# A change to a kernel

A Trainium2 kernel in Tile for eight cores. Each change is traced through the code before it is run; then its result is given, and at the end why.

## The inputs

From the reference program:

~~~python
kernel_name = 'mk_decoder_preln_d1_seqx_r8_404d3a'
~~~

The reference program's inputs, by name, type and shape, before any split over the cores:

~~~text
x: bfloat16 [4, 256, 256]
ctx_2048: bfloat16 [4, 256, 256]
L0_attn_w_qkv: bfloat16 [768, 256]
L0_attn_w_o: bfloat16 [256, 256]
L0_ffn_w1: bfloat16 [1024, 256]
L0_ffn_b1: bfloat16 [1024]
L0_ffn_w2: bfloat16 [256, 1024]
L0_ffn_b2: bfloat16 [256]
~~~

## The kernel

This version passes the check below. Lines that stand in the diff are not repeated here, as marked.

~~~python
import numpy as np
import ml_dtypes
from concourse import mybir
import concourse.bass as bass
from concourse.libnrt import PhysicalAddress, get_dma_mask_from_physical, logical_to_physical_core_id
A = mybir.AluOpType
F = mybir.ActivationFunctionType
# ... lines 8 to 16 stand in the diff
        "ctx_2048": (("core_a", "core_b"), None, None),
    }
def kernel(tc, ins, outs):
    nc = tc.nc
    V, S, T, G, SP = nc.vector, nc.scalar, nc.tensor, nc.gpsimd, nc.sync
    x, ctx = ins["x"], ins["ctx_2048"]
# ... lines 23 to 281 stand in the diff
~~~

## The check

Each version is built for the chip and then run in the instruction-level simulator with its race detector on. The run must end, and the outputs must be finite and agree with the reference within bounds. A version can fail by a data race, a semaphore race, a deadlock, NaN or inf, wrong values, a read of memory that it has not written, or a refusal by the build. The simulator fills memory that was never written with NaN and refuses most reads of bytes that still belong to an earlier tile. Tile gives a tile its slot at its first write; tiles of one tag take their slots in the order in which the code first writes them, while other ready work may be reordered; a deadlock over slots is found when the kernel is built.

## Change 1, to the kernel above

~~~diff
--- before.py
+++ after.py
@@ -8,9 +8,13 @@
 X = mybir.AxisListType.X
 f32 = mybir.dt.float32
 bf = mybir.dt.bfloat16
+i32 = mybir.dt.int32
 ET = mybir.EngineType
 MAGIC = 12582912.0
 NEG = -1.0e9
+SC32 = float(1.0 / np.sqrt(np.float32(32.0)))
+RLO, RHI = 1.0e-20, 1.0e25
+SAFE_BITS = int(np.float32(128 * 24).view(np.int32))
 def input_shard_spec():
     return {
         "x": (("core_a", "core_b"), None, None),
@@ -23,259 +27,477 @@
     wqkv, wo = ins["L0_attn_w_qkv"], ins["L0_attn_w_o"]
     w1, b1, w2, b2 = ins["L0_ffn_w1"], ins["L0_ffn_b1"], ins["L0_ffn_w2"], ins["L0_ffn_b2"]
     out = outs[0]
-    ident_d = nc.inline_tensor(np.eye(128, dtype=ml_dtypes.bfloat16), name="ident_d")
+    id_np = np.zeros((128, 160), np.float32)
+    id_np[:, 0:128] = np.eye(128)
+    id_np[np.arange(128), 128 + np.arange(128) % 32] = 1.0
+    id_d = nc.inline_tensor(id_np.astype(ml_dtypes.bfloat16), name="id_d")
+    cn = np.zeros((2, 128, 256), np.float32)
     mb_np = np.zeros((2, 128, 256), np.float32)
     for h in range(2):
         for p in range(128):
-            row = 64 * (p // 32) + 32 * h + p % 32
-            mb_np[h, p, row + 1:] = NEG
+            mb_np[h, p, 64 * (p // 32) + 32 * h + p % 32 + 1:] = NEG
+            for s in range(2):
+                cn[h, p, 128 * s + 64 * s + 32 * h + p % 32 + 1:128 * s + 128] = NEG
+    cn_d = nc.inline_tensor(cn.astype(ml_dtypes.bfloat16), name="cn_d")
     mask_d = nc.inline_tensor(mb_np, name="mask_d")
-    pm_np = np.zeros((128, 2), np.float32)
-    for p in range(128):
-        pm_np[p, (p // 16) % 2] = 1.0
-    pm_d = nc.inline_tensor(pm_np, name="pm_d")
     with (
         tc.tile_pool(name="c", bufs=1) as cp,
         tc.tile_pool(name="w", bufs=2) as wp,
-        tc.tile_pool(name="ps", bufs=4, space=bass.MemoryType.PSUM) as ps,
+        tc.tile_pool(name="pb", bufs=1, space=bass.MemoryType.PSUM) as pb,
         tc.tile_pool(name="pt", bufs=2, space=bass.MemoryType.PSUM) as pt,
-        tc.tile_pool(name="pa", bufs=1, space=bass.MemoryType.PSUM) as pa,
     ):
-        hid = SP.partition_id() % 2
-        hv = V.partition_id() % 2
-        xa = cp.tile([128, 2, 256], bf, name="xa")
-        SP.dma_start(out=xa[:], in_=x[0, :, :].rearrange("(t p) d -> p t d", p=128))
-        wq = cp.tile([128, 6, 256], bf, name="wq")
-        S.dma_start(out=wq[:], in_=wqkv[:, :].rearrange("(t p) d -> p t d", p=128))
-        ident = cp.tile([128, 128], bf, name="ident")
-        SP.dma_start(out=ident[:], in_=ident_d[:, :])
-        pm = cp.tile([128, 2], f32, name="pm")
-        SP.dma_start(out=pm[:], in_=pm_d[:, :])
-        xo = cp.tile([128, 256], bf, name="xo")
-        cx = cp.tile([128, 256], bf, name="cx")
-        for j in range(4):
-            SP.dma_start(out=xo[32 * j:32 * j + 32, :], in_=x[0, bass.ds(hid * 32 + 64 * j, 32), :])
-            SP.dma_start(out=cx[32 * j:32 * j + 32, :], in_=ctx[0, bass.ds(hid * 32 + 64 * j, 32), :])
-        maskb = cp.tile([128, 256], f32, name="maskb")
-        SP.dma_start(out=maskb[:], in_=mask_d[bass.ds(hid, 1), :, :].rearrange("o p k -> (o p) k"))
-        wot = cp.tile([128, 2, 256], bf, name="wot")
-        S.dma_start(out=wot[:], in_=wo[:, :].rearrange("(t p) d -> p t d", p=128))
-        w1t = cp.tile([128, 8, 256], bf, name="w1t")
-        S.dma_start(out=w1t[:], in_=w1[:, :].rearrange("(t p) d -> p t d", p=128))
-        w2t = cp.tile([128, 2, 1024], bf, name="w2t")
-        S.dma_start(out=w2t[:], in_=w2[:, :].rearrange("(t p) d -> p t d", p=128))
-        b1b = cp.tile([128, 1024], bf, name="b1b")
-        SP.dma_start(out=b1b[:], in_=b1[:].unsqueeze(0).broadcast_to((128, 1024)))
-        b2b = cp.tile([128, 256], bf, name="b2b")
-        SP.dma_start(out=b2b[:], in_=b2[:].unsqueeze(0).broadcast_to((128, 256)))
-        ones = cp.tile([128, 128], f32, name="ones")
-        V.memset(ones[:], 1.0)
-        nhalf = cp.tile([128, 1], f32, name="nhalf")
-        V.memset(nhalf[:], -0.5)
-        gath = cp.tile([128, 8, 256], bf, name="gath")
-        G.memset(gath[:], 0.0)
-        def transp(dst3, srcs, evac):
-            n = len(srcs)
-            p = pt.tile([128, 8, 128], bf, tag="pt", name="ptt")
-            for i, s in enumerate(srcs):
-                T.transpose(p[:, i, :], s, ident[:])
-            evac(dst3, p[:, :n, :])
+        def bank(tag, name):
+            return pb.tile([128, 512], f32, tag=tag, name=name)
+        def tbank(tag, name):
+            return pb.tile([128, 8, 128], bf, tag=tag, name=name)
         cpv = lambda d, s: V.tensor_copy(d, s)
         cps = lambda d, s: S.activation(d, s, F.Copy)
         sgn = lambda d, s: S.activation(d, s, F.Sign)
-        wqT = cp.tile([128, 2, 6, 128], bf, name="wqT")
-        for dt in range(2):
-            transp(wqT[:, dt, :, :], [wq[:, t, 128 * dt:128 * dt + 128] for t in range(6)], cpv if dt else cps)
-        woT = cp.tile([128, 2, 2, 128], bf, name="woT")
-        transp(woT[:].rearrange("p a b c -> p (a b) c"),
-               [wot[:, t, 128 * dt:128 * dt + 128] for dt in range(2) for t in range(2)], cpv)
-        w1T = cp.tile([128, 2, 8, 128], bf, name="w1T")
-        for dt in range(2):
-            transp(w1T[:, dt, :, :], [w1t[:, t, 128 * dt:128 * dt + 128] for t in range(8)], sgn)
-        w2T = cp.tile([128, 8, 2, 128], bf, name="w2T")
-        for hh in range(2):
-            transp(w2T[:, 4 * hh:4 * hh + 4, :, :].rearrange("p a b c -> p (a b) c"),
-                   [w2t[:, t, 128 * o:128 * o + 128] for o in range(4 * hh, 4 * hh + 4) for t in range(2)], sgn)
-        cxT = cp.tile([128, 2, 128], bf, name="cxT")
-        transp(cxT[:], [cx[:, 128 * nb:128 * nb + 128] for nb in range(2)], cpv)
-        wsum = cp.tile([128, 2], f32, name="wsum")
-        V.tensor_reduce(wsum[:, 0:1], w1t[:].rearrange("p a b -> p (a b)"), X, A.add, apply_absolute_value=True)
-        V.tensor_reduce(wsum[:, 1:2], w2t[:].rearrange("p a b -> p (a b)"), X, A.add, apply_absolute_value=True)
-        pw = pa.tile([128, 2], f32, tag="pa", name="pw")
-        T.matmul(pw[:], ones[:], wsum[:], start=True, stop=True)
-        wmean = cp.tile([128, 2], f32, name="wmean")
-        V.tensor_scalar(wmean[:], pw[:], 1.0 / (1024 * 256), 1.0 / 127.0, A.mult, A.mult)
-        def rpow(dst, src, eps):
-            t = wp.tile([128, 1], f32, tag="rp", name="rp")
-            V.tensor_scalar(t[:], src, eps, None, A.add)
-            G.tensor_tensor(dst, t[:], nhalf[:], A.pow)
-        def ln(dst, src):
-            st = wp.tile([128, 6], f32, tag="st", name="st")
-            mv = wp.tile([128, 2], f32, tag="mv", name="mv")
-            r = wp.tile([128, 1], f32, tag="r", name="r")
-            V.bn_stats(st[:], src)
-            V.bn_aggr(mv[:], st[:])
-            rpow(r[:], mv[:, 1:2], 1e-5)
-            V.tensor_scalar(dst, src, mv[:, 0:1], r[:], A.subtract, A.mult)
-        xn = cp.tile([128, 2, 256], bf, name="xn")
-        for t in range(2):
-            ln(xn[:, t, :], xa[:, t, :])
-        xnT = cp.tile([128, 2, 256], bf, name="xnT")
-        transp(xnT[:].rearrange("p a (b c) -> p (a b) c", b=2),
-               [xn[:, t, 128 * dt:128 * dt + 128] for dt in range(2) for t in range(2)], cpv)
-        KT = cp.tile([128, 2, 256], bf, name="KT")
-        QTz = cp.tile([128, 2, 2, 128], bf, name="QTz")
-        Vs = cp.tile([128, 2, 256], bf, name="Vs")
-        for et in range(2):
-            pk = ps.tile([128, 512], f32, tag="ps", name="pk")
+        gd = nc.dram_tensor("gd", (4, 256, 256), bf)
+        mine = cp.tile([128, 256], bf, name="mine")
+        with tc.manual_schedule():
+            warm = cp.tile([128, 512], bf, name="warm")
+            V.memset(warm[:], 0.0)
+            nhalf = cp.tile([128, 2], f32, name="nhalf")
+            V.memset(nhalf[:], -0.5)
+            dum = cp.tile([128, 1], f32, name="dum")
+            xa = cp.tile([128, 2, 256], bf, name="xa")
+            SP.dma_start(out=xa[:], in_=x[0, :, :].rearrange("(t p) d -> p t d", p=128))
+            wq = cp.tile([128, 6, 256], bf, name="wq")
+            S.dma_start(out=wq[:, 0:4, :], in_=wqkv[0:512, :].rearrange("(t p) d -> p t d", p=128))
+            idt = cp.tile([128, 160], bf, name="idt")
+            SP.dma_start(out=idt[:], in_=id_d[:, :])
+            S.dma_start(out=wq[:, 4:6, :], in_=wqkv[512:768, :].rearrange("(t p) d -> p t d", p=128))
+            ident = idt[:, 0:128]
+            S.activation(dum[:], nhalf[:, 0:1], F.Exp)
+            hv = V.partition_id() % 2
+            hid = SP.partition_id() % 2
+            cst = cp.tile([128, 256], bf, name="cst")
+            SP.dma_start(out=cst[:], in_=cn_d[bass.ds(hid, 1), :, :].rearrange("o p k -> (o p) k"))
+            xo = cp.tile([128, 256], bf, name="xo")
+            cx = cp.tile([128, 256], bf, name="cx")
+            for t, s in ((xo, x), (cx, ctx)):
+                src = s[0, :, :].rearrange("(j h r) d -> h j r d", h=2, r=32)[bass.ds(hid, 1)]
+                SP.dma_start(out=t[:], in_=src.rearrange("o j r d -> (o j) r d"))
+            wot = cp.tile([128, 2, 256], bf, name="wot")
+            SP.dma_start(out=wot[:], in_=wo[:, :].rearrange("(t p) d -> p t d", p=128))
+            w1t = cp.tile([128, 8, 256], bf, name="w1t")
+            SP.dma_start(out=w1t[:], in_=w1[:, :].rearrange("(t p) d -> p t d", p=128))
+            w2t = cp.tile([128, 2, 1024], bf, name="w2t")
+            SP.dma_start(out=w2t[:], in_=w2[:, :].rearrange("(t p) d -> p t d", p=128))
+            b1r = cp.tile([2, 1024], bf, name="b1r")
+            SP.dma_start(out=b1r[:], in_=b1[:].unsqueeze(0).broadcast_to((2, 1024)))
+            b2b = cp.tile([128, 256], bf, name="b2b")
+            SP.dma_start(out=b2b[:], in_=b2[:].unsqueeze(0).broadcast_to((128, 256)))
+            maskb = cp.tile([128, 256], f32, name="maskb")
+            SP.dma_start(out=maskb[:], in_=mask_d[bass.ds(hid, 1), :, :].rearrange("o p k -> (o p) k"))
+            wqTz = cp.tile([128, 2, 2, 2, 128], bf, name="wqTz")
+            V.memset(wqTz[:], 0.0)
+            ones = cp.tile([128, 128], f32, name="ones")
+            V.memset(ones[:], 1.0)
+            oneb = cp.tile([128, 1], bf, name="oneb")
+            V.memset(oneb[:], 1.0)
+            Vs = cp.tile([128, 2, 16, 17], bf, name="Vs")
+            V.memset(Vs[:, :, :, 16:17], 1.0)
+            cxT = cp.tile([128, 2, 4, 33], bf, name="cxT")
+            V.memset(cxT[:, :, :, 32:33], 1.0)
+            E2 = cp.tile([128, 4, 2, 2, 128], bf, name="E2")
+            V.memset(E2[:, :, :, :, 0:64], 0.0)
+            pw0 = bank("mm", "pw0")
+            for i in range(7):
+                T.matmul(pw0[:], warm[:, 0:128], warm[:], start=True, stop=True)
+            st1 = cp.tile([128, 2, 6], f32, name="st1")
+            mv1 = cp.tile([128, 2, 2], f32, name="mv1")
+            rr = cp.tile([128, 2], f32, name="rr1")
+            for t in range(2):
+                V.bn_stats(st1[:, t, :], xa[:, t, :])
+                V.bn_aggr(mv1[:, t, :], st1[:, t, :])
+            def rsq(dst, var, eps):
+                n = dst.shape[1]
+                ve = wp.tile([128, 2], f32, tag="ve", name="ve")
+                V.tensor_scalar(ve[:, 0:n], var, eps, None, A.add)
+                G.tensor_tensor(dst, ve[:, 0:n], nhalf[:, 0:n], A.pow)
+            rsq(rr[:], mv1[:, :, 1], 1e-5)
+            wqT = cp.tile([128, 2, 4, 128], bf, name="wqT")
+            pkq = pt.tile([128, 8, 128], bf, tag="pt", name="pkq")
+            for i in (2, 3, 0, 1):
+                for dt in range(2):
+                    T.transpose(pkq[:, 4 * dt + i, :], wq[:, i, 128 * dt:128 * dt + 128], ident)
+            pkq4 = pkq[:].rearrange("p (d e) c -> p d e c", d=2)
+            cps(wqT[:, :, 0:2, :], pkq4[:, :, 2:4, :])
+            for par in range(2):
+                V.tensor_copy(wqTz[:, :, par, :, :].rearrange("p d e (a b c) -> p d (e a) b c", b=2, c=16)[:, :, :, par, :],
+                              pkq4[:, :, 0:2, :].rearrange("p d e (a b c) -> p d (e a) b c", b=2, c=16)[:, :, :, par, :])
+            xn = cp.tile([128, 2, 256], bf, name="xn")
+            for t in range(2):
+                V.tensor_scalar(xn[:, t, :], xa[:, t, :], mv1[:, t, 0:1], rr[:, t:t + 1], A.subtract, A.mult)
+            pvw = pt.tile([128, 8, 128], bf, tag="pt", name="pvw")
+            for i in range(2):
+                for dt in range(2):
+                    T.transpose(pvw[:, 2 * dt + i, :], wq[:, 4 + i, 128 * dt:128 * dt + 128], ident)
+            cps(wqT[:, :, 2:4, :], pvw[:, 0:4, :].rearrange("p (d e) c -> p d e c", d=2))
+            pxn = tbank("s3", "pxn")
+            for t in range(2):
+                for dt in range(2):
+                    T.transpose(pxn[:, 2 * dt + t, :], xn[:, t, 128 * dt:128 * dt + 128], ident)
+            xnT = cp.tile([128, 2, 256], bf, name="xnT")
+            xnTo = cp.tile([128, 2, 128], bf, name="xnTo")
+            V.tensor_copy(xnT[:].rearrange("p a b -> p (a b)"), pxn[:, 0:4, :].rearrange("p a b -> p (a b)"))
+            V.tensor_copy(xnTo[:].rearrange("p a (o j r) -> p (a j) o r", o=1, r=32),
+                          pxn[:, 0:4, :].rearrange("p a (j t r) -> p (a j) t r", t=2, r=32)[:, :, bass.ds(hv, 1), :])
+            KT = cp.tile([128, 2, 256], bf, name="KT")
+            QTz = cp.tile([128, 2, 2, 128], bf, name="QTz")
+            pk, pq, pv = bank("s0", "pk"), bank("s1", "pq"), bank("s2", "pv")
+            for et in range(2):
+                for dt in range(2):
+                    T.matmul(pk[:, 256 * et:256 * et + 256], wqT[:, dt, et, :], xnT[:, dt, :], start=dt == 0, stop=dt == 1)
+                cps(KT[:, et, :], pk[:, 256 * et:256 * et + 256])
+            for et in range(2):
+                for par in range(2):
+                    c0 = 256 * et + 128 * par
+                    for dt in range(2):
+                        T.matmul(pq[:, c0:c0 + 128], wqTz[:, dt, par, et, :], xnTo[:, dt, :], start=dt == 0, stop=dt == 1)
+                cpv(QTz[:, et, :, :].rearrange("p a b -> p (a b)"), pq[:, 256 * et:256 * et + 256])
+            E1 = cp.tile([128, 4, 2, 2, 128], bf, name="E1")
+            i32b = idt[:, 128:160].unsqueeze(1).broadcast_to((128, 4, 32))
+            def scores1(p):
+                r0 = 32 * p
+                sc = bank("s%d" % p, "sc1")
+                for et in range(2):
+                    T.matmul(sc[:, 256 * et:256 * et + 256], KT[r0:r0 + 32, et, 0:128],
+                             QTz[r0:r0 + 32, et, :, :].rearrange("p a b -> p (a b)"), start=et == 0, stop=False)
+                for s in range(2):
+                    T.matmul(sc[:].rearrange("p (h j r) -> p h j r", h=4, r=32)[:, :, s, :],
+                             cst[r0:r0 + 32, 128 * s:128 * s + 128], i32b[r0:r0 + 32], start=False, stop=s == 1)
+                return sc
+            def exps1(p, sc):
+                S.activation(E1[:, p, :, :, :].rearrange("p a b c -> p (a b c)"), sc[:], F.Exp, scale=0.25)
+            def scores2(p):
+                r0 = 32 * p
+                sc = bank("s%d" % p, "sc2")
+                for et in range(2):
+                    T.matmul(sc[:, 128 * et:128 * et + 128], KT[r0:r0 + 32, et, 128:256],
+                             QTz[r0:r0 + 32, et, :, 64:128], start=et == 0, stop=False)
+                for s in range(2):
+                    T.matmul(sc[:, 0:256].rearrange("p (h j r) -> p h j r", h=4, r=32)[:, :, s, :],
+                             cst[r0:r0 + 32, 128 * s:128 * s + 128], i32b[r0:r0 + 32], start=False, stop=s == 1)
+                return sc
+            def exps2(p, sc):
+                S.activation(E2[:, p, :, :, 64:128].rearrange("p a b c -> p (a b) c"),
+                             sc[:, 0:256].rearrange("p (a c) -> p a c", c=64), F.Exp, scale=0.25)
+            pav = bank("mm", "pav")
+            av = pav[:, 0:272].rearrange("p (h d) -> p h d", d=17)
+            def avs(p):
+                for et in range(2):
+                    for par in range(2):
+                        h = et * 8 + p * 2 + par
+                        T.matmul(av[:, h, :], E1[:, p, et, par, :], Vs[:, 0, h, :], start=True, stop=False)
+                        T.matmul(av[:, h, :], E2[:, p, et, par, :], Vs[:, 1, h, :], start=False, stop=True)
+            sc = scores1(3)
+            exps1(3, sc)
+            sc = scores1(0)
+            exps1(0, sc)
+            for kt in range(2):
+                for dt in range(2):
+                    T.matmul(pv[:, 256 * kt:256 * kt + 256], xnT[:, dt, 128 * kt:128 * kt + 128],
+                             wqT[:, dt, 2:4, :].rearrange("p a b -> p (a b)"), start=dt == 0, stop=dt == 1)
+            for kt in range(2):
+                V.tensor_copy(Vs[:, kt, :, 0:16], pv[:, 256 * kt:256 * kt + 256].rearrange("p (h d) -> p h d", h=16))
+            sc = scores1(1)
+            exps1(1, sc)
+            sc = scores2(3)
+            exps2(3, sc)
+            sc = scores2(0)
+            exps2(0, sc)
+            avs(3)
+            sc = scores2(1)
+            exps2(1, sc)
+            avs(0)
+            sc = scores1(2)
+            exps1(2, sc)
+            po = bank("po", "po")
+            T.matmul(po[:, 0:256], ident, xo[:], start=True, stop=False)
+            woT = cp.tile([128, 2, 2, 128], bf, name="woT")
+            pwo = pt.tile([128, 8, 128], bf, tag="pt", name="pwo")
             for dt in range(2):
-                T.matmul(pk[:, 0:256], wqT[:, dt, 2 + et, :], xnT[:, dt, :], start=dt == 0, stop=dt == 1)
-            S.activation(KT[:, et, :], pk[:, 0:256], F.Copy)
-            pq = ps.tile([128, 512], f32, tag="ps", name="pq")
+                for t in range(2):
+                    T.transpose(pwo[:, 2 * dt + t, :], wot[:, t, 128 * dt:128 * dt + 128], ident)
+            for nb in range(2):
+                T.transpose(pwo[:, 4 + nb, :], cx[:, 128 * nb:128 * nb + 128], ident)
+            cpv(woT[:].rearrange("p a b c -> p (a b c)"), pwo[:, 0:4, :].rearrange("p a b -> p (a b)"))
+            cpv(cxT[:, :, :, 0:32], pwo[:, 4:6, :].rearrange("p n (g c) -> p n g c", g=4))
+            wsum = cp.tile([128, 8], f32, name="wsum")
+            for i in range(4):
+                V.tensor_reduce(wsum[:, i:i + 1], w1t[:, 2 * i:2 * i + 2, :].rearrange("p a b -> p (a b)"), X, A.add,
+                                apply_absolute_value=True)
+            avs(1)
+            sc = scores2(2)
+            exps2(2, sc)
+            w1T = cp.tile([128, 2, 8, 128], bf, name="w1T")
+            pw1 = []
             for dt in range(2):
-                T.matmul(pq[:, 0:256], wqT[:, dt, et, :], xnT[:, dt, :], start=dt == 0, stop=dt == 1)
-            own = pq[:, 0:256].rearrange("p (j t r) -> p t j r", t=2, r=32)[:, bass.ds(hv, 1), :, :]
-            for par in range(2):
-                V.tensor_scalar(QTz[:, par, et, :].rearrange("p (o j r) -> p o j r", o=1, j=4), own, pm[:, par:par + 1], None, A.mult)
-            pv = ps.tile([128, 512], f32, tag="ps", name="pv")
+                p = pt.tile([128, 8, 128], bf, tag="pt", name="pw1")
+                for t in range(8):
+                    T.transpose(p[:, t, :], w1t[:, t, 128 * dt:128 * dt + 128], ident)
+                pw1.append(p)
+                if dt == 0:
+                    avs(2)
             for dt in range(2):
-                T.matmul(pv[:, 0:256], xnT[:, dt, 128 * et:128 * et + 128],
-                         wqT[:, dt, 4:6, :].rearrange("p a b -> p (a b)"), start=dt == 0, stop=dt == 1)
-            V.tensor_copy(Vs[:, et, :], pv[:, 0:256])
-        cxa = cp.tile([128, 256], bf, name="cxa")
-        for h in range(16):
-            et, p, par = h // 8, (h % 8) // 2, h % 2
-            r0 = 32 * p
-            sc = ps.tile([128, 512], f32, tag="ps", name="sc")
-            T.matmul(sc[:, 0:256], QTz[r0:r0 + 32, par, et, :], KT[r0:r0 + 32, et, :], start=True, stop=True)
-            sm = wp.tile([128, 256], f32, tag="sm", name="sm")
-            V.scalar_tensor_tensor(sm[:], sc[:, 0:256], 0.25, maskb[:], A.mult, A.add)
-            nm = wp.tile([128, 1], f32, tag="nm", name="nm")
-            V.tensor_reduce(nm[:], sm[:], X, A.max, negate=True)
-            e = wp.tile([128, 256], bf, tag="e", name="e")
-            su = wp.tile([128, 1], f32, tag="su", name="su")
-            S.activation(e[:], sm[:], F.Exp, bias=nm[:], accum_out=su[:])
-            rc = wp.tile([128, 1], f32, tag="rc", name="rc")
-            V.reciprocal(rc[:], su[:])
-            eT = wp.tile([128, 2, 128], bf, tag="eT", name="eT")
-            transp(eT[:], [e[:, 0:128], e[:, 128:256]], cpv)
-            o = ps.tile([128, 512], f32, tag="ps", name="o")
-            for kt in range(2):
-                T.matmul(o[:, 0:16], eT[:, kt, :], Vs[:, kt, 16 * h:16 * h + 16], start=kt == 0, stop=kt == 1)
-            V.tensor_scalar(cxa[:, 16 * h:16 * h + 16], o[:, 0:16], rc[:], None, A.mult)
-        cxaT = cp.tile([128, 2, 128], bf, name="cxaT")
-        transp(cxaT[:], [cxa[:, 0:128], cxa[:, 128:256]], cpv)
-        po = ps.tile([128, 512], f32, tag="ps", name="po")
-        for dt in range(2):
-            T.matmul(po[:, 0:256], cxaT[:, dt, :], woT[:, dt, :, :].rearrange("p a b -> p (a b)"), start=dt == 0, stop=dt == 1)
-        x1 = cp.tile([128, 256], f32, name="x1")
-        V.tensor_tensor(x1[:], po[:, 0:256], xo[:], A.add)
-        z = cp.tile([128, 256], bf, name="z")
-        ln(z[:], x1[:])
-        xr = pa.tile([128, 256], f32, tag="xr", name="xr")
-        sc32 = float(1.0 / np.sqrt(np.float32(32.0)))
-        for g in range(4):
-            r0 = 32 * g
-            for mb in range(2):
-                sc = ps.tile([128, 512], f32, tag="ps", name="sc")
-                T.matmul(sc[:, 0:256], z[r0:r0 + 32, 128 * mb:128 * mb + 128], cx[r0:r0 + 32, :], start=True, stop=True)
+                sgn(w1T[:, dt, :, :], pw1[dt][:])
+            rc = cp.tile([128, 24], f32, name="rc")
+            V.reciprocal(rc[:, 0:16], av[:, :, 16])
+            cxa = cp.tile([128, 256], bf, name="cxa")
+            V.tensor_tensor(cxa[:].rearrange("p (h d) -> p h d", d=16), av[:, :, 0:16],
+                            rc[:, 0:16].unsqueeze(2).broadcast_to((128, 16, 16)), A.mult)
+            cxaT = cp.tile([128, 2, 128], bf, name="cxaT")
+            def oproj(po, stop):
+                for dt in range(2):
+                    T.matmul(po[:, 0:256], cxaT[:, dt, :], woT[:, dt, :, :].rearrange("p a b -> p (a b)"), start=False,
+                             stop=stop and dt == 1)
+            def cxat():
+                p = tbank("s0", "pcx")
+                for dt in range(2):
+                    T.transpose(p[:, dt, :], cxa[:, 128 * dt:128 * dt + 128], ident)
+                cpv(cxaT[:].rearrange("p a b -> p (a b)"), p[:, 0:2, :].rearrange("p a b -> p (a b)"))
+            z = cp.tile([128, 256], bf, name="z")
+            mvz = cp.tile([128, 2], f32, name="mvz")
+            def ln2(po):
+                st = wp.tile([128, 6], f32, tag="st", name="st")
+                r = wp.tile([128, 1], f32, tag="r", name="r")
+                V.bn_stats(st[:], po[:, 0:256])
+                V.bn_aggr(mvz[:], st[:])
+                rsq(r[:], mvz[:, 1:2], 1e-5)
+                V.tensor_scalar(z[:], po[:, 0:256], mvz[:, 0:1], r[:], A.subtract, A.mult)
+            cxat()
+            oproj(po, True)
+            ln2(po)
+            EX = cp.tile([128, 4, 2, 256], bf, name="EX")
+            prx = bank("mm", "prx")
+            rx = prx[:, 0:264].rearrange("p (m g c) -> p m g c", m=2, g=4)
+            scx = []
+            for g in (1, 2, 3, 0):
+                r0 = 32 * g
+                sc = bank("s%d" % g, "scx")
+                for nb in range(2):
+                    T.matmul(sc[:, 256 * nb:256 * nb + 256], cx[r0:r0 + 32, 128 * nb:128 * nb + 128], z[r0:r0 + 32, :],
+                             start=True, stop=True)
+                scx.append((g, sc))
+            px = bank("po", "px")
+            T.matmul(px[:, 0:256], ident, xo[:], start=True, stop=False)
+            oproj(px, False)
+            for g, sc in scx:
+                S.activation(EX[:, g, :, :].rearrange("p a b -> p (a b)"), sc[:], F.Exp, scale=SC32)
+                for mb in range(2):
+                    for nb in range(2):
+                        T.matmul(rx[:, mb, g, :], EX[:, g, nb, 128 * mb:128 * mb + 128], cxT[:, nb, g, :],
+                                 start=nb == 0, stop=nb == 1)
+            S.activation(dum[:], EX[:, 0, 1, 255:256], F.Gelu)
+            for i in range(4):
+                V.tensor_reduce(wsum[:, 4 + i:5 + i], w2t[:, i // 2, 512 * (i % 2):512 * (i % 2) + 512], X, A.add,
+                                apply_absolute_value=True)
+            V.reciprocal(rc[:, 16:24].rearrange("p (m g) -> p m g", m=2), rx[:, :, :, 32])
+            xr = cp.tile([128, 2, 4, 32], bf, name="xr")
+            V.tensor_tensor(xr[:], rx[:, :, :, 0:32],
+                            rc[:, 16:24].rearrange("p (m g) -> p m g", m=2).unsqueeze(3).broadcast_to((128, 2, 4, 32)), A.mult)
+            def xadd(po):
+                for mb in range(2):
+                    T.matmul(po[:, 256:257], xr[:, mb, :, :].rearrange("p g c -> p (g c)"), oneb[:], start=False, stop=False)
+                for mb in range(2):
+                    T.matmul(po[:, 128 * mb:128 * mb + 128], xr[:, mb, :, :].rearrange("p g c -> p (g c)"), ident,
+                             start=False, stop=mb == 1)
+            xadd(px)
+            cl = cp.tile([128, 24], f32, name="cl")
+            eq = cp.tile([128, 24], bf, name="eq")
+            G.tensor_scalar(cl[:], rc[:], RLO, RHI, A.max, A.min)
+            w2T = cp.tile([128, 8, 2, 128], bf, name="w2T")
+            for hh in range(2):
+                p = pt.tile([128, 8, 128], bf, tag="pt", name="pw2")
+                for o in range(4):
+                    for t in range(2):
+                        T.transpose(p[:, 2 * o + t, :], w2t[:, t, 128 * (4 * hh + o):128 * (4 * hh + o) + 128], ident)
+                sgn(w2T[:, 4 * hh:4 * hh + 4, :, :].rearrange("p a b c -> p (a b) c"), p[:])
+            wm2 = cp.tile([128, 8], f32, name="wm2")
+            wmean = cp.tile([128, 2], f32, name="wmean")
+            rvs = []
+            def side():
+                V.tensor_tensor(eq[:], cl[:], rc[:], A.is_equal)
+                pw = bank("s3", "pw")
+                T.matmul(pw[:, 0:8], ones[:], wsum[:], start=True, stop=True)
+                T.matmul(pw[0:1, 8:32], oneb[:], eq[:], start=True, stop=True)
+                V.tensor_reduce(wm2[:, 0:2], pw[:, 0:8].rearrange("p (a b) -> p a b", a=2), X, A.add)
+                V.tensor_scalar(wmean[:], wm2[:, 0:2], 1.0 / (1024 * 256), 1.0 / 127.0, A.mult, A.mult)
+                fl0 = cp.tile([1, 24], f32, name="fl0")
+                fl = cp.tile([1, 1], f32, name="fl")
+                S.activation(fl0[:], pw[0:1, 8:32], F.Copy, accum_out=fl[:])
+                return fl
+            def ffn(po, first):
+                m2 = wp.tile([128, 1], f32, tag="m2", name="m2")
+                V.scalar_tensor_tensor(m2[:], po[:, 256:257], 1.0 / 256, mvz[:, 0:1], A.mult, A.add)
+                xc = wp.tile([128, 256], f32, tag="xc", name="xc")
+                V.tensor_scalar(xc[:], po[:, 0:256], m2[:], None, A.subtract)
+                am = wp.tile([128, 1], f32, tag="am", name="am")
+                V.tensor_reduce(am[:], xc[:], X, A.max, apply_absolute_value=True)
+                m = wp.tile([128, 1], f32, tag="m", name="m")
+                V.tensor_scalar(m[:], am[:], float(1e-5 * 16 * np.sqrt(1e-11)), 1.0 / 127.0, A.max, A.mult)
+                st = wp.tile([128, 6], f32, tag="st", name="st")
+                mv = wp.tile([128, 2], f32, tag="mv", name="mv")
+                r = wp.tile([128, 1], f32, tag="qr", name="qr")
+                V.reciprocal(r[:], m[:])
+                t = wp.tile([128, 256], f32, tag="qt", name="qt")
+                V.tensor_scalar(t[:], xc[:], r[:], MAGIC, A.mult, A.add)
+                xq = wp.tile([128, 256], bf, tag="xq", name="xq")
+                V.tensor_scalar(xq[:], t[:], MAGIC, None, A.subtract)
+                V.bn_stats(st[:], xc[:])
+                V.bn_aggr(mv[:], st[:])
+                v1 = wp.tile([128, 1], f32, tag="v1", name="v1")
+                V.tensor_scalar(v1[:], mv[:, 1:2], 256.0 * (1.0 + 1e-6), 256.0 * 1e-11, A.mult, A.add)
+                g1 = wp.tile([128, 1], f32, tag="g1", name="g1")
+                G.tensor_tensor(g1[:], v1[:], nhalf[:, 0:1], A.pow)
+                p = pt.tile([128, 8, 128], bf, tag="pt", name="pxq")
+                for dt in range(2):
+                    T.transpose(p[:, dt, :], xq[:, 128 * dt:128 * dt + 128], ident)
+                xqT = wp.tile([128, 2, 128], bf, tag="xqT", name="xqT")
+                cpv(xqT[:].rearrange("p a b -> p (a b)"), p[:, 0:2, :].rearrange("p a b -> p (a b)"))
+                fl = side() if first else None
+                a1 = wp.tile([128, 1], f32, tag="a1", name="a1")
+                V.tensor_scalar(a1[:], am[:], g1[:], 1e-5, A.mult, A.max)
+                V.tensor_tensor(a1[:], a1[:], wmean[:, 0:1], A.mult)
+                ia = wp.tile([128, 1], f32, tag="ia", name="ia")
+                V.reciprocal(ia[:], a1[:])
+                hl = wp.tile([128, 2], bf, tag="hl", name="hl")
+                V.tensor_copy(hl[:, 0:1], ia[:])
+                V.tensor_tensor(hl[:, 1:2], ia[:], hl[:, 0:1], A.subtract)
+                hlT = wp.tile([2, 128], bf, tag="hlT", name="hlT")
+                hh = wp.tile([128, 1024], f32, tag="hh", name="hh")
+                hsq = wp.tile([128, 1024], bf, tag="hsq", name="hsq")
+                ssq = wp.tile([128, 1], f32, tag="ssq", name="ssq")
+                ams = wp.tile([128, 4], f32, tag="ams", name="ams")
+                phs = []
+                for c in range(2):
+                    ph = bank("s%d" % c, "ph")
+                    for dt in range(2):
+                        T.matmul(ph[:], xqT[:, dt, :], w1T[:, dt, 4 * c:4 * c + 4, :].rearrange("p a b -> p (a b)"),
+                                 start=dt == 0, stop=False)
+                    if c == 0:
+                        T.transpose(p[0:2, 2, :], hl[:], ident)
+                        cpv(hlT[:], p[0:2, 2, :])
+                    phs.append(ph)
+                for c in range(2):
+                    T.matmul(phs[c][:], hlT[:], b1r[:, 512 * c:512 * c + 512], start=False, stop=True)
+                if first:
+                    rvs.append(nc.values_load(fl[:].bitcast(i32), engines=(ET.PE, ET.Activation, ET.DVE, ET.Pool),
+                                              skip_runtime_bounds_check_because="any bit pattern is only compared with a constant"))
+                for c in range(4):
+                    S.activation(hh[:, 256 * c:256 * c + 256], phs[c // 2][:, 256 * (c % 2):256 * (c % 2) + 256], F.Gelu, scale=a1[:])
+                    V.tensor_reduce(ams[:, c:c + 1], hh[:, 256 * c:256 * c + 256], X, A.max, apply_absolute_value=True)
+                xb = wp.tile([128, 256], f32, tag="xb", name="xb")
+                am2 = wp.tile([128, 1], f32, tag="am2", name="am2")
+                V.tensor_reduce(am2[:], ams[:], X, A.max)
+                m = wp.tile([128, 1], f32, tag="m", name="m")
+                V.tensor_scalar(m[:], am2[:], float(1e-5 * 32 * 1e-3), 1.0 / 127.0, A.max, A.mult)
+                r = wp.tile([128, 1], f32, tag="qr", name="qr")
+                V.reciprocal(r[:], m[:])
+                t = wp.tile([128, 1024], f32, tag="qt2", name="qt2")
+                hq = wp.tile([128, 1024], bf, tag="hq", name="hq")
+                NV = 640
+                V.tensor_scalar(t[:, 0:NV], hh[:, 0:NV], r[:], MAGIC, A.mult, A.add)
+                S.activation(t[:, NV:1024], hh[:, NV:1024], F.Copy, scale=r[:], bias=MAGIC)
+                V.tensor_scalar(hq[:, 0:NV], t[:, 0:NV], MAGIC, None, A.subtract)
+                S.activation(hq[:, NV:1024], t[:, NV:1024], F.Copy, bias=-MAGIC)
+                hqT = wp.tile([128, 8, 128], bf, tag="hqT", name="hqT")
+                p = pt.tile([128, 8, 128], bf, tag="pt", name="phq")
+                py = bank("s2", "py")
+                for i in range(8):
+                    T.transpose(p[:, i, :], hq[:, 128 * i:128 * i + 128], ident)
+                cpv(hqT[:, 0:5, :].rearrange("p a b -> p (a b)"), p[:, 0:5, :].rearrange("p a b -> p (a b)"))
+                cps(hqT[:, 5:8, :].rearrange("p a b -> p (a b)"), p[:, 5:8, :].rearrange("p a b -> p (a b)"))
+                S.activation(hsq[:], hh[:], F.Square, accum_out=ssq[:])
+                for o in range(8):
+                    T.matmul(py[:, 0:256], hqT[:, o, :], w2T[:, o, :, :].rearrange("p a b -> p (a b)"), start=o == 0, stop=o == 7)
+                V.tensor_tensor(xb[:], po[:, 0:256], b2b[:], A.add)
+                g2 = wp.tile([128, 1], f32, tag="g2", name="g2")
+                rsq(g2[:], ssq[:], 1024.0 * 1e-6)
+                a2 = wp.tile([128, 1], f32, tag="a2", name="a2")
+                V.tensor_scalar(a2[:], am2[:], g2[:], 1e-5, A.mult, A.max)
+                V.tensor_tensor(a2[:], a2[:], wmean[:, 1:2], A.mult)
+                V.scalar_tensor_tensor(mine[:], py[:, 0:256], a2[:], xb[:], A.mult, A.add)
+            ffn(px, True)
+        with tc.If(rvs[0] < SAFE_BITS):
+            for h in range(16):
+                et, p, par = h // 8, (h % 8) // 2, h % 2
+                r0 = 32 * p
+                sc = bank("s%d" % p, "sc")
+                T.matmul(sc[:, 0:256], QTz[r0:r0 + 32, et, par, :], KT[r0:r0 + 32, et, :], start=True, stop=True)
+                sm = wp.tile([128, 256], f32, tag="sm", name="sm")
+                V.scalar_tensor_tensor(sm[:], sc[:, 0:256], 0.25, maskb[:], A.mult, A.add)
                 nm = wp.tile([128, 1], f32, tag="nm", name="nm")
-                V.tensor_reduce(nm[:], sc[:, 0:256], X, A.max, negate=True)
-                nms = wp.tile([128, 1], f32, tag="nms", name="nms")
-                V.tensor_scalar(nms[:], nm[:], sc32, None, A.mult)
-                e = wp.tile([128, 256], f32, tag="ef", name="ef")
+                V.tensor_reduce(nm[:], sm[:], X, A.max, negate=True)
+                e = wp.tile([128, 256], bf, tag="e", name="e")
                 su = wp.tile([128, 1], f32, tag="su", name="su")
-                S.activation(e[:], sc[:, 0:256], F.Exp, bias=nms[:], scale=sc32, accum_out=su[:])
-                rc = wp.tile([128, 1], f32, tag="rc", name="rc")
-                V.reciprocal(rc[:], su[:])
-                en = wp.tile([128, 256], bf, tag="en", name="en")
-                V.tensor_scalar(en[:], e[:], rc[:], None, A.mult)
+                S.activation(e[:], sm[:], F.Exp, bias=nm[:], accum_out=su[:])
+                rc1 = wp.tile([128, 1], f32, tag="rc", name="rc1")
+                V.reciprocal(rc1[:], su[:])
                 eT = wp.tile([128, 2, 128], bf, tag="eT", name="eT")
-                transp(eT[:], [en[:, 0:128], en[:, 128:256]], cpv)
-                for nb in range(2):
-                    T.matmul(xr[r0:r0 + 32, 128 * mb:128 * mb + 128], cxT[:, nb, r0:r0 + 32], eT[:, nb, :],
-                             start=nb == 0, stop=nb == 1)
-        x2 = cp.tile([128, 256], f32, name="x2")
-        V.tensor_tensor(x2[:], xr[:], x1[:], A.add)
-        st = wp.tile([128, 6], f32, tag="st", name="st")
-        mv = wp.tile([128, 2], f32, tag="mv", name="mv")
-        V.bn_stats(st[:], x2[:])
-        V.bn_aggr(mv[:], st[:])
-        xc = cp.tile([128, 256], f32, name="xc")
-        V.tensor_scalar(xc[:], x2[:], mv[:, 0:1], None, A.subtract)
-        def quant(dst, src, src_flat, floor, n):
-            am = wp.tile([128, 1], f32, tag="am", name="am")
-            V.tensor_reduce(am[:], src_flat, X, A.max, apply_absolute_value=True)
-            m = wp.tile([128, 1], f32, tag="m", name="m")
-            V.tensor_scalar(m[:], am[:], floor, 1.0 / 127.0, A.max, A.mult)
-            r = wp.tile([128, 1], f32, tag="qr", name="qr")
-            V.reciprocal(r[:], m[:])
-            t = wp.tile([128, n], f32, tag="qt%d" % n, name="qt")
-            V.tensor_scalar(t[:], src, r[:], MAGIC, A.mult, A.add)
-            V.tensor_scalar(dst, t[:], MAGIC, None, A.subtract)
-            return am
-        v1 = wp.tile([128, 1], f32, tag="v1", name="v1")
-        V.tensor_scalar(v1[:], mv[:, 1:2], 256.0 * (1.0 + 1e-6), 256.0 * 1e-11, A.mult, A.add)
-        g1 = wp.tile([128, 1], f32, tag="g1", name="g1")
-        G.tensor_tensor(g1[:], v1[:], nhalf[:], A.pow)
-        xq = cp.tile([128, 256], bf, name="xq")
-        am1 = quant(xq[:], xc[:], xc[:], float(1e-5 * 16 * np.sqrt(1e-11)), 256)
-        a1 = cp.tile([128, 1], f32, name="a1")
-        V.tensor_scalar(a1[:], am1[:], g1[:], 1e-5, A.mult, A.max)
-        V.tensor_tensor(a1[:], a1[:], wmean[:, 0:1], A.mult)
-        xqT = cp.tile([128, 2, 128], bf, name="xqT")
-        transp(xqT[:], [xq[:, 0:128], xq[:, 128:256]], cpv)
-        hpre = cp.tile([128, 1024], f32, name="hpre")
-        hh = cp.tile([128, 1024], f32, name="hh")
-        hsq = cp.tile([128, 512], f32, name="hsq")
-        ssq = cp.tile([128, 2], f32, name="ssq")
-        for c in range(2):
-            ph = ps.tile([128, 512], f32, tag="ps", name="ph")
-            for dt in range(2):
-                T.matmul(ph[:], xqT[:, dt, :], w1T[:, dt, 4 * c:4 * c + 4, :].rearrange("p a b -> p (a b)"),
-                         start=dt == 0, stop=dt == 1)
-            V.scalar_tensor_tensor(hpre[:, 512 * c:512 * c + 512], ph[:], a1[:], b1b[:, 512 * c:512 * c + 512], A.mult, A.add)
-            S.activation(hh[:, 512 * c:512 * c + 512], hpre[:, 512 * c:512 * c + 512], F.Gelu)
-            S.activation(hsq[:], hh[:, 512 * c:512 * c + 512], F.Square, accum_out=ssq[:, c:c + 1])
-        hq = cp.tile([128, 1024], bf, name="hq")
-        am2 = quant(hq[:], hh[:], hh[:], float(1e-5 * 32 * 1e-3), 1024)
-        v2 = wp.tile([128, 1], f32, tag="v2", name="v2")
-        V.tensor_tensor(v2[:], ssq[:, 0:1], ssq[:, 1:2], A.add)
-        V.tensor_scalar(v2[:], v2[:], 1024.0 * 1e-6, None, A.add)
-        g2 = wp.tile([128, 1], f32, tag="g2", name="g2")
-        G.tensor_tensor(g2[:], v2[:], nhalf[:], A.pow)
-        a2 = cp.tile([128, 1], f32, name="a2")
-        V.tensor_scalar(a2[:], am2[:], g2[:], 1e-5, A.mult, A.max)
-        V.tensor_tensor(a2[:], a2[:], wmean[:, 1:2], A.mult)
-        xb = cp.tile([128, 256], f32, name="xb")
-        V.tensor_tensor(xb[:], x2[:], b2b[:], A.add)
-        hqT = cp.tile([128, 8, 128], bf, name="hqT")
-        transp(hqT[:], [hq[:, 128 * i:128 * i + 128] for i in range(8)], cpv)
-        py = ps.tile([128, 512], f32, tag="ps", name="py")
-        for o in range(8):
-            T.matmul(py[:, 0:256], hqT[:, o, :], w2T[:, o, :, :].rearrange("p a b -> p (a b)"), start=o == 0, stop=o == 7)
-        mine = cp.tile([128, 256], bf, name="mine")
-        V.scalar_tensor_tensor(mine[:], py[:, 0:256], a2[:], xb[:], A.mult, A.add)
-        with tc.collective(replica_groups=[list(range(8))], shared_outs=[gath[:]], sems=1) as cc:
+                pe = pt.tile([128, 8, 128], bf, tag="pt", name="pe")
+                for kt in range(2):
+                    T.transpose(pe[:, kt, :], e[:, 128 * kt:128 * kt + 128], ident)
+                cpv(eT[:], pe[:, 0:2, :])
+                o = bank("mm", "o")
+                for kt in range(2):
+                    T.matmul(o[:, 0:16], eT[:, kt, :], Vs[:, kt, h, 0:16], start=kt == 0, stop=kt == 1)
+                V.tensor_scalar(cxa[:, 16 * h:16 * h + 16], o[:, 0:16], rc1[:], None, A.mult)
+            po = bank("po", "pof")
+            T.matmul(po[:, 0:256], ident, xo[:], start=True, stop=False)
+            cxat()
+            oproj(po, True)
+            ln2(po)
+            px = bank("po", "pxf")
+            T.matmul(px[:, 0:256], ident, xo[:], start=True, stop=False)
+            oproj(px, False)
+            for g in range(4):
+                r0 = 32 * g
+                for mb in range(2):
+                    sc = bank("s%d" % g, "sc")
+                    T.matmul(sc[:, 0:256], z[r0:r0 + 32, 128 * mb:128 * mb + 128], cx[r0:r0 + 32, :], start=True, stop=True)
+                    nm = wp.tile([128, 1], f32, tag="nm", name="nm")
+                    V.tensor_reduce(nm[:], sc[:, 0:256], X, A.max, negate=True)
+                    nms = wp.tile([128, 1], f32, tag="nms", name="nms")
+                    V.tensor_scalar(nms[:], nm[:], SC32, None, A.mult)
+                    e = wp.tile([128, 256], bf, tag="e", name="e")
+                    su = wp.tile([128, 1], f32, tag="su", name="su")
+                    S.activation(e[:], sc[:, 0:256], F.Exp, bias=nms[:], scale=SC32, accum_out=su[:])
+                    rc1 = wp.tile([128, 1], f32, tag="rc", name="rc1")
+                    V.reciprocal(rc1[:], su[:])
+                    eT = wp.tile([128, 2, 128], bf, tag="eT", name="eT")
+                    pe = pt.tile([128, 8, 128], bf, tag="pt", name="pe")
+                    for nb in range(2):
+                        T.transpose(pe[:, nb, :], e[:, 128 * nb:128 * nb + 128], ident)
+                    cpv(eT[:], pe[:, 0:2, :])
+                    o = bank("mm", "o")
+                    for nb in range(2):
+                        T.matmul(o[:, 0:32], eT[:, nb, :], cxT[:, nb, g, 0:32], start=nb == 0, stop=nb == 1)
+                    V.tensor_scalar(xr[:, mb, g, :], o[:, 0:32], rc1[:], None, A.mult)
+            xadd(px)
+            ffn(px, False)
+        with tc.collective(replica_groups=[list(range(8))], shared_outs=[gd[:, :, :]], sems=1) as cc:
             (recv,) = cc.sems
-            for arm in tc.SwitchCoreId([ET.Pool], n=256):
+            for arm in tc.SwitchCoreId([ET.Pool, ET.SP], n=256):
                 rank = arm.logical % 8
                 if rank == 0:
                     total = 0
                     for r in range(1, 8):
                         src = logical_to_physical_core_id(arm.logical + r, arm.node_id_4, trn_type="TRN2")
                         total += bin(get_dma_mask_from_physical(src, int(arm) % 128)).count("1")
-                    G.tensor_copy(gath[:, 0, :], mine[:])
-                    cc.wait_entry_barrier(synchronizes=[gath[:]])
-                    cc.wait_inc(recv, total, acquire=[gath[:]])
+                    cc.wait_entry_barrier(synchronizes=[gd[:, :, :]])
+                    cc.wait_inc(recv, total, acquire=[gd[:, :, :]])
+                    SP.dma_start(out=out[0, :, :].rearrange("(j h r) d -> h j r d", h=2, r=32)[0], in_=mine[:])
+                    SP.dma_start(out=out[1:4, :, :].rearrange("b (p s) d -> (b p) (s d)", s=8),
+                                 in_=gd[1:4, :, :].rearrange("b (p s) d -> (b p) (s d)", s=8))
+                    SP.dma_start(out=out[0, :, :].rearrange("(j h r) d -> h j r d", h=2, r=32)[1],
+                                 in_=gd[0, :, :].rearrange("(j h r) d -> h j r d", h=2, r=32)[1])
                 else:
                     dst = logical_to_physical_core_id(arm.logical - rank, arm.node_id_4, trn_type="TRN2")
                     pa0 = PhysicalAddress.from_phys(dst, node_id=arm.node_id_4)
                     mask = get_dma_mask_from_physical(int(arm) % 128, dst)
-                    cc.remote_dma(gath[:, rank, :], mine[:], remote_sem=recv, pid=pa0.pnc, routing_id=pa0.rid,
-                                  dma_engine_mask=mask)
-        for r in range(8):
-            b, hb = r // 2, r % 2
-            for j in range(4):
-                eng = SP if (r + j) % 2 else S
-                eng.dma_start(out=out[b, 64 * j + 32 * hb:64 * j + 32 * hb + 32, :], in_=gath[32 * j:32 * j + 32, r, :])
+                    cc.remote_dma(gd[rank // 2, :, :].rearrange("(j h r) d -> h j r d", h=2, r=32)[rank % 2], mine[:], remote_sem=recv,
+                                  pid=pa0.pnc, routing_id=pa0.rid, dma_engine_mask=mask)
~~~

### Trace

1. The hunks, in order.
   - Constants: `i32`, `SC32`, `RLO`, `RHI`, `SAFE_BITS` (bits of 3072.0).
   - Inline tensors: `id_d` 128x160, `cn_d` mask bias; `pm_d` removed.
   - PSUM pools: `ps` and `pa` give way to `pb` (bufs=1; tags mm, s0–s3, po), beside `pt` (bufs=2).
   - Preparation under `tc.manual_schedule()`: loads, memsets, LN, `wqTz`, K/Q/V.
   - Self-attention with transposed scores, `E1`/`E2`, a ones column in `Vs`.
   - Output projection and residual in PSUM, `ln2`, cross attention through `EX`, `xadd`.
   - `side`, `ffn`, `values_load`, and a fallback under `tc.If`.
   - Gather through DRAM `gd` instead of SBUF `gath`; output DMAs only on rank 0.

2. PSUM space. `pb` has six tags with one bank each, and `pt` has two. A [128,512] f32 tile and a [128,8,128] bf16 tile are both 2048 bytes per partition. The total is 8 banks of 8, so it fits exactly.

3. Does a one-slot tag deadlock?
   - s3 holds pxn (read by the xnT and xnTo copies), sc1, sc2, scx, pw. s0 holds pk, sc1, sc2, pcx, scx, ph. s2 holds pv, sc1, sc2, scx, py.
   - Each tile's last reader is written before the next tile's first write. `scores1(0)` follows the KT copies, and `scores1(2)` follows the Vs copies.
   - `pv` is named early but first written after `scores1(0)`; nothing else takes s2 in between.
   - For mm: pw0 has no reader, and pav ends at the cxa multiply, before rx is written. For po: `ln2` reads before px is first written.
   - `pt` alternates pkq, pvw, pwo, pw1, pw1, pw2, pw2, pxq, phq. The second pw1 takes pwo's slot, already read. No cycle appears.

4. Accumulation bits in `scores1`. `start=et==0` on columns 0:256 clears the whole bank's bits. The et=1 matmul on 256:512 finds clear bits and overwrites. The two mask matmuls then add on set bits. The Trainium skill's PSUM page gives exactly this idiom for disjoint columns, so all 512 columns are defined before the Exp.

5. Is the causal mask right?
   - Query column j is row 64j+32h+r. For s=0,1, `cn` masks local keys from 64s+32h+r+1 to 127.
   - In keys 0:128, only j=0,1 need it; j=2,3 see every key. In keys 128:256, columns 64:128 are j=2,3, whose local offset is again 64s+32h+r.
   - Queries j=0,1 on late keys come from the zeros that the memset put in `E2[..., 0:64]`.
   - `i32b` at rows r0..r0+31 is a diagonal, so each query receives its own row. Masked entries become exp(-2.5e8)=0.

6. Q and K layouts. pkq slots 0,1 are Q and 2,3 are K in each dt. wqT[0:2] takes K; wqTz takes Q columns of one parity over zeros. Head et*8+p*2+par sits at column 32p+16par, matching par. xnTo selects t=hv from (j t r); slot 2dt+t with j=0,1 yields row blocks in order. Contents agree.

7. `avs`: each head starts and ends its two-matmul group before the next start. A later start clears bits, not data, so finished heads remain. The three mm users hold 512, 272 and 264 columns, each within a bank. Column 16 is the softmax sum.

8. Residual and projection. `po` starts with ident·xo, later accumulates two oproj matmuls, and no other start hits that bank. `px` repeats this. Column 256 is first written with start=False after px's start cleared the bank, so the first write overwrites and the second adds. m2 = sum/256 + mvz mean, which is the mean of x1 + xr. The transposed xr matmuls land as [gc, m], matching the former layout.

9. Cross attention. `sc[n,m]` uses cx as stationary and z as moving; rx[m,33] sums EX·cxT, with column 32 preset to 1. cxT[:, :, :, 0:32] is filled from pwo slots 4,5. The four row groups write four banks, so no two row tiles meet in one bank.

10. Could engines collide on a bank? Both V and S read phq and pkq, and PE writes pk's second half while S reads its first. Tile serializes two engines on the same bank within a tensor, whichever engines they are. That closes it.

11. Engine legality. `G.tensor_scalar` on cl/rc and the pow operations use SBUF only. V instructions take at most one PSUM tensor. `pw[0:1, 8:32]` receives oneb^T·eq. The second start in pw clears quadrant 0 bits but leaves wsum's product. Reductions go to f32 outputs.

12. The guard. fl sums 24 columns of 128 ones = 3072 when every reciprocal is in range; positive float bits order as integers. `values_load` serves PE, Activation, DVE and Pool, exactly the engines used inside the If. The If body issues no SP work. fl is written by `accum_out` earlier in order. In the normal case the body is skipped and `mine` already holds the first ffn's result.

13. FFN. ph adds b1/a1 as hi+lo rows through K=2; Gelu with scale=a1 restores xw·a1+b1. `hl` transposes into p slot 2 after p[:,0:2] was read, and hlT precedes both bias matmuls. hq is split at 640, a multiple of 128. hqT is copied in 5+3 blocks, so all eight are filled. ssq sums all 1024.

14. The gather. Ranks 1..7 write gd[rank//2] half rank%2. Rank 0 reads gd[1:4] and half 1 of gd[0], exactly seven regions, while its own half comes from `mine`. The unwritten half is never read. `wait_inc(..., acquire=[gd])` precedes SP's reads, and Tile carries the dependency. Is the missing `out` write on other ranks a fault? Before, those ranks emitted zeroed gath rows, which could not match a reference, so rank 0 appears to be the one compared.

15. DMA shapes. `t[:]` is [128,256] while its source is (4,32,256), as with `mine` and gd. Element order agrees; whether the builder insists on equal ranks is not shown. The Trainium skill does not say.

16. Forecast: no ordering or value fault was found. The riskiest access is SP's read of gd after remote writes, closed by `cc.wait_inc(recv, total, acquire=[gd[:, :, :]])`. The remaining doubt lies in unequal DMA ranks, `values_load`, and remote writes to DRAM. A pass is expected.

Verdict before the run: it passes the check (chance of passing: 75 in 100).

### Result

The version passed the check.

## Why change 1 passed

A near version produced NaN or inf:

~~~text
concourse.bass_interp.WorkerFailure: Worker process crashed during simulation: 3 (exit code 1), 5 (exit code 1), 6 (exit code 1), 8 (exit code 1)
Worker 3 raised bass_rust.NonfiniteError: gd has 32768 nan elements, 100%
(The other workers' errors are in this exception's `raised`, and on stderr.)
~~~

From that version to this one:

~~~diff
--- before.py
+++ after.py
@@ -482,5 +482,5 @@
         with tc.collective(replica_groups=[list(range(8))], shared_outs=[gd[:, :, :]], sems=1) as cc:
             (recv,) = cc.sems
-            for arm in tc.SwitchCoreId([ET.Pool], n=256):
+            for arm in tc.SwitchCoreId([ET.Pool, ET.SP], n=256):
                 rank = arm.logical % 8
                 if rank == 0:
@@ -491,4 +491,9 @@
                     cc.wait_entry_barrier(synchronizes=[gd[:, :, :]])
                     cc.wait_inc(recv, total, acquire=[gd[:, :, :]])
+                    SP.dma_start(out=out[0, :, :].rearrange("(j h r) d -> h j r d", h=2, r=32)[0], in_=mine[:])
+                    SP.dma_start(out=out[1:4, :, :].rearrange("b (p s) d -> (b p) (s d)", s=8),
+                                 in_=gd[1:4, :, :].rearrange("b (p s) d -> (b p) (s d)", s=8))
+                    SP.dma_start(out=out[0, :, :].rearrange("(j h r) d -> h j r d", h=2, r=32)[1],
+                                 in_=gd[0, :, :].rearrange("(j h r) d -> h j r d", h=2, r=32)[1])
                 else:
                     dst = logical_to_physical_core_id(arm.logical - rank, arm.node_id_4, trn_type="TRN2")
@@ -497,7 +502,2 @@
                     cc.remote_dma(gd[rank // 2, :, :].rearrange("(j h r) d -> h j r d", h=2, r=32)[rank % 2], mine[:], remote_sem=recv,
                                   pid=pa0.pnc, routing_id=pa0.rid, dma_engine_mask=mask)
-        S.dma_start(out=out[0, :, :].rearrange("(j h r) d -> h j r d", h=2, r=32)[0], in_=mine[:])
-        S.dma_start(out=out[0, :, :].rearrange("(j h r) d -> h j r d", h=2, r=32)[1],
-                    in_=gd[0, :, :].rearrange("(j h r) d -> h j r d", h=2, r=32)[1])
-        SP.dma_start(out=out[1:4, :, :].rearrange("b (p s) d -> (b p) (s d)", s=8),
-                     in_=gd[1:4, :, :].rearrange("b (p s) d -> (b p) (s d)", s=8))
~~~

On seven of the eight cores `gd` is never written. It is a per-core `nc.dram_tensor`, the pushes from ranks 1 to 7 all go to rank 0, and nothing fills it beforehand, whereas the earlier kernel zeroed `gath` with `G.memset(gath[:], 0.0)`. So any read of `gd` must happen on rank 0 only.

The near version placed the output DMAs after the switch, so every core ran them. Its message, "gd has 32768 nan elements, 100%", fits the read of half 1 of `gd[0]`: 4 x 32 x 256 = 32768. The read of `gd[1:4]` would cover 196608 elements, so the `S.dma_start` of that half is the likely one. The simulator's NaN fill makes the unwritten bytes visible.

In this version the same reads stand under `if rank == 0:`, and `tc.SwitchCoreId([ET.Pool, ET.SP], n=256)` brings SP into the arms. On rank 0 `cc.wait_inc(recv, total, acquire=[gd[:, :, :]])` itself holds no engine, but it makes the later reads of `gd` wait for the count. The six halves of `gd[1:4]` and half 1 of `gd[0]` are the seven regions pushed; rank 0's own half comes from `mine`.

The deciding rules come from the code and the message.

On a chip. No chip run of this version is shown, and a pass in the simulator leaves that open.

The trace in hindsight. The forecast was right. Step 14 decided it: seven pushed regions match the seven read, the local half comes from `mine`, and `acquire=` orders SP's reads. It did not reach the nearer risk, that `gd` holds nothing on the other seven cores, so the position of the reads inside the rank 0 arm is what keeps NaN away; it only asked about the missing `out` writes there. Step 7's count of three mm users leaves out the fallback's `o = bank("mm", "o")` tiles, which write 16 or 32 columns of the same tag under `tc.If`. Step 14's "so rank 0 appears to be the one compared" and step 15's unequal DMA ranks rested on guesses. The pass settles that the build accepts those shapes and that `out` may stay unwritten on the other ranks; it also settles the doubts in step 16 about `values_load` and remote writes to DRAM, for this checker only.

To carry over. When a gather buffer that was zeroed on every core becomes a DRAM tensor filled only on the receiving rank, check that each read of it stands in that rank's arm, behind the `acquire=` of its count.
